# Reordering of the per-pair stages on the scalar, vector and tensor queues, and a pass-by-pass K/V projection

A Trainium2 kernel in raw Bass, reviewed for correctness before it was run.

## The reference

~~~python
import numpy as np
import jax
import jax.numpy as jnp
def _softmax(x, axis=-1):
    return jax.nn.softmax(x, axis=axis)
def _gelu(x):
    return jax.nn.gelu(x, approximate=True)
def _silu(x):
    return jax.nn.silu(x)
def _sigmoid(x):
    return jax.nn.sigmoid(x)
def _layernorm(x, axis=-1, eps=1e-05):
    m = jnp.mean(x, axis=axis, keepdims=True)
    v = jnp.var(x, axis=axis, keepdims=True)
    return (x - m) / jnp.sqrt(v + eps)
def _scatter_add(tgt, idx, src, axis=0):
    return tgt.at[idx].add(src)
def _segment_sum(src, seg, n):
    return jax.ops.segment_sum(src, seg, n)
kernel_name = 'mk_conv_seq_d1_conv_nchw512_r4_563306'
def setup_inputs(seed: int=0):
    np.random.seed(seed)
    _w = jnp.asarray
    def _rec_inputs():
        import jax
        import jax.numpy as jnp
        _gk = jax.random.key(seed)
        x = -0.000125 + 0.9999 * jax.random.normal(jax.random.fold_in(_gk, 1), (16, 128, 16, 16), jnp.float32)
        return x
    x = _rec_inputs()
    def _L0_conv_setup():
        import jax, jax.numpy as jnp
        import numpy as np
        B, C, H, W, HEADS = (16, 128, 16, 16, 8)
        EPS = 1e-05
        key = jax.random.key(seed)
        ks = jax.random.split(key, 5)
        s = C ** (-0.5)
        return {'x': jax.random.normal(ks[0], (B, C, H, W), dtype=jnp.float32), 'Wq': jax.random.normal(ks[1], (C, C), dtype=jnp.float32) * s, 'Wk': jax.random.normal(ks[2], (C, C), dtype=jnp.float32) * s, 'Wv': jax.random.normal(ks[3], (C, C), dtype=jnp.float32) * s, 'Wo': jax.random.normal(ks[4], (C, C), dtype=jnp.float32) * s, 'gamma': jnp.ones((C,), dtype=jnp.float32), 'beta': jnp.zeros((C,), dtype=jnp.float32)}
    _L0_conv_all = _L0_conv_setup()
    _L0_conv_in = {k: v for k, v in _L0_conv_all.items() if k in ('Wq', 'Wk', 'Wv', 'Wo', 'gamma', 'beta')}
    del _L0_conv_all
    return {'x': x, 'L0_conv_Wq': _L0_conv_in['Wq'], 'L0_conv_Wk': _L0_conv_in['Wk'], 'L0_conv_Wv': _L0_conv_in['Wv'], 'L0_conv_Wo': _L0_conv_in['Wo'], 'L0_conv_gamma': _L0_conv_in['gamma'], 'L0_conv_beta': _L0_conv_in['beta']}
def reference(x, L0_conv_Wq, L0_conv_Wk, L0_conv_Wv, L0_conv_Wo, L0_conv_gamma, L0_conv_beta):
    import jax
    import jax.numpy as jnp
    def _L0_conv_ref(x, Wq, Wk, Wv, Wo, gamma, beta):
        import jax, jax.numpy as jnp
        import numpy as np
        B, C, H, W, HEADS = (16, 128, 16, 16, 8)
        EPS = 1e-05
        Bb, Cc, Hh, Ww = x.shape
        d = Cc // HEADS
        n = Hh * Ww
        def proj(Wt):
            return jnp.einsum('oc,bchw->bohw', Wt, x).reshape(Bb, HEADS, d, n)
        q = proj(Wq)
        k = proj(Wk)
        v = proj(Wv)
        k = jax.nn.softmax(k, axis=-2)
        context = jnp.einsum('bhdn,bhen->bhde', k, v)
        out = jnp.einsum('bhdn,bhde->bhen', q, context)
        out = out.reshape(Bb, Cc, Hh, Ww)
        out = jnp.einsum('oc,bchw->bohw', Wo, out)
        y = out + x
        mean = jnp.mean(y, axis=(0, 2, 3), keepdims=True)
        var = jnp.var(y, axis=(0, 2, 3), keepdims=True)
        yn = (y - mean) * jax.lax.rsqrt(var + EPS)
        return yn * gamma[None, :, None, None] + beta[None, :, None, None]
    def _gn(v, G=32, eps=1e-05):
        B_, C_, H_, W_ = v.shape
        g = v.reshape(B_, G, C_ // G, H_, W_)
        m = jnp.mean(g, axis=(2, 3, 4), keepdims=True)
        s = jnp.var(g, axis=(2, 3, 4), keepdims=True)
        return ((g - m) / jnp.sqrt(s + eps)).reshape(v.shape)
    def _ln_c(v, eps=1e-06):
        m = jnp.mean(v, axis=1, keepdims=True)
        s = jnp.var(v, axis=1, keepdims=True)
        return (v - m) / jnp.sqrt(s + eps)
    def _ln_t(v, eps=1e-05):
        m = jnp.mean(v, axis=-1, keepdims=True)
        s = jnp.var(v, axis=-1, keepdims=True)
        return (v - m) / jnp.sqrt(s + eps)
    def _to_tokens(v):
        B_, C_, H_, W_ = v.shape
        return v.reshape(B_, C_, H_ * W_).transpose(0, 2, 1)
    def _from_tokens(t, like):
        B_, C_, H_, W_ = like.shape
        return t.transpose(0, 2, 1).reshape(B_, C_, H_, W_)
    x = _L0_conv_ref(x, L0_conv_Wq, L0_conv_Wk, L0_conv_Wv, L0_conv_Wo, L0_conv_gamma, L0_conv_beta)
    return x
_drawn_inputs = setup_inputs
def setup_inputs(seed=0):
    import zlib
    import numpy as np
    out = dict(_drawn_inputs(seed))
    spreads = {'L0_conv_gamma': (1.0, 0.2), 'L0_conv_beta': (0.0, 0.1)}
    factors = {}
    for name, (base, spread) in spreads.items():
        noise = np.random.default_rng([zlib.crc32(name.encode()), seed]).standard_normal(out[name].shape)
        drawn = base * np.exp(spread * noise) if base else spread * noise
        out[name] = jnp.asarray(drawn.astype(out[name].dtype))
    for name, factor in factors.items():
        out[name] = (out[name] * factor).astype(out[name].dtype)
    return out
~~~

## The kernel before

This version passed the check below.

~~~python
from contextlib import ExitStack
import concourse.bass as bass
from concourse import mybir
ALU = mybir.AluOpType
ACT = mybir.ActivationFunctionType
AX = mybir.AxisListType
F32 = mybir.dt.float32
F32R = mybir.dt.float32r
BF16 = mybir.dt.bfloat16
B = 16
C = 128
N = 256
HEADS = 8
D = C // HEADS
CH = N // 128
PAIRS = B // 2
PN = 2 * N
EPS = 1e-5
def attention_batchnorm(nc: bass.Bass, x, w, affine, out):
    with ExitStack() as ctx:
        def sb(name, shape, dt=F32):
            return ctx.enter_context(nc.sbuf_tensor(name, shape, dt))
        def ps(name, shape, dt=F32):
            return ctx.enter_context(nc.psum_tensor(name, shape, dt))
        def sem(name):
            return ctx.enter_context(nc.semaphore(name))
        w_sb = sb("w_sb", [C, 4 * C])
        wkv = w_sb[:, 0:2 * C]
        wq = w_sb[:, 2 * C:3 * C]
        woT = w_sb[:, 3 * C:4 * C]
        wkv_hi = sb("wkv_hi", [C, 2 * C], F32R)
        wkv_lo = sb("wkv_lo", [C, 2 * C], F32R)
        head_mask = sb("head_mask", [C, C])
        identity = sb("identity", [C, 2, C], BF16)
        gamma_beta = sb("gamma_beta", [C, 2])
        x_sb = sb("x_sb", [C, PAIRS, PN])
        y_sb = sb("y_sb", [C, PAIRS, PN])
        x_hi = sb("x_hi", [C, PAIRS, PN], F32R)
        x_lo = sb("x_lo", [C, PAIRS, PN], F32R)
        k_max = sb("k_max", [128, PAIRS, 2, CH * HEADS])
        probs = sb("probs", [128, PAIRS, 2 * CH, C])
        k_sum = sb("k_sum", [128, PAIRS, 2, CH * HEADS])
        k_inv = sb("k_inv", [128, PAIRS, 2, CH * HEADS])
        v_sb = sb("v_sb", [128, PAIRS, 2 * CH, C])
        ct_sb = sb("ct_sb", [C, PAIRS, 2, C])
        u_sb = sb("u_sb", [C, PAIRS, 2 * C])
        a_hi = sb("a_hi", [C, PAIRS, 2 * C], F32R)
        a_lo = sb("a_lo", [C, PAIRS, 2 * C], F32R)
        warm = sb("warm", [C, 512], BF16)
        stats = sb("stats", [C, PAIRS * 6])
        mean_var = sb("mean_var", [C, 2])
        eps = sb("eps", [C, 1])
        std = sb("std", [C, 1])
        rstd = sb("rstd", [C, 1])
        scale = sb("scale", [C, 1])
        shift = sb("shift", [C, 1])
        kv_ps = ps("kv_ps", [128, 2, 2 * CH, 2 * C])
        ct_ps = ps("ct_ps", [C, 512])
        u_ps = ps("u_ps", [C, 512])
        a_ps = ps("a_ps", [C, 512])
        y_ps = ps("y_ps", [C, PN])
        wkv_landed = sem("wkv_landed")
        wqo_landed = sem("wqo_landed")
        warm_set = sem("warm_set")
        eps_set = sem("eps_set")
        affine_landed = sem("affine_landed")
        x_landed = [sem(f"x_landed{i}") for i in range(6)]
        mask_zeroed = sem("mask_zeroed")
        consts_ready = sem("consts_ready")
        w_hi_ready = sem("w_hi_ready")
        w_lo_ready = sem("w_lo_ready")
        x_hi_ready = sem("x_hi_ready")
        x_lo_ready = sem("x_lo_ready")
        first_lo_ready = sem("first_lo_ready")
        kv_ready = sem("kv_ready")
        max_ready = sem("max_ready")
        shift_ready = sem("shift_ready")
        exp_ready = sem("exp_ready")
        sum_ready = sem("sum_ready")
        inv_ready = sem("inv_ready")
        probs_ready = sem("probs_ready")
        v_ready = sem("v_ready")
        ct_ready = sem("ct_ready")
        ct_masked = sem("ct_masked")
        u_ready = sem("u_ready")
        u_copied = sem("u_copied")
        a_ready = sem("a_ready")
        a_hi_ready = sem("a_hi_ready")
        a_lo_ready = sem("a_lo_ready")
        y_ready = sem("y_ready")
        y_copied = sem("y_copied")
        y_counted = sem("y_counted")
        aggregated = sem("aggregated")
        rstd_ready = sem("rstd_ready")
        scale_ready = sem("scale_ready")
        shift_final = sem("shift_final")
        std_ready = sem("std_ready")
        out_by_vector = sem("out_by_vector")
        out_by_scalar = sem("out_by_scalar")
        stored = sem("stored")
        PIECES = [(0, 1), (1, 2), (2, 4), (4, 6), (6, 8), (8, 16)]
        x_view = x_sb[:, :, :].rearrange("c p (b n) -> c (p b) n", n=N)
        y_view = y_sb[:, :, :].rearrange("c p (b n) -> c (p b) n", n=N)
        y_all = y_sb[:, :, :].rearrange("c p n -> c (p n)")
        BY_VECTOR = [(0, N), (N, PN), (PN, 2 * PN), (3 * PN, 4 * PN), (4 * PN, 5 * PN), (5 * PN, 6 * PN)]
        BY_SCALAR = [2, 7, 6]
        STORES = [(0, 1, 1, 0), (1, 4, 3, 0), (4, 6, 0, 1), (6, 8, 4, 0), (8, 12, 6, 0), (12, 16, 0, 3)]
        LAG_C, LAG_A, LAG_Y = 2, 3, 4
        WARM_UP = 7
        AHEAD = 3
        BY_POOL = 2
        def parts(p):
            return [(0, 1), (1, 2)] if p == 0 else [(0, 2)]
        def run_slots(*stages):
            for t in range(-2, PAIRS + 6):
                for stage, lag in stages:
                    if 0 <= t - lag < PAIRS:
                        stage(t - lag)
        block = ctx.enter_context(nc.Block())
        @block.sync
        def _(sp):
            sp.dma_start(w_sb[:, 0:2 * C], w[:, 0:2 * C]).then_inc(wkv_landed, 16)
            for i, (lo, hi) in enumerate(PIECES):
                sp.dma_start(x_view[:, lo:hi, :], x[lo:hi].rearrange("b c n -> c b n")).then_inc(x_landed[i], 16)
                if i == 3:
                    sp.dma_start(w_sb[:, 2 * C:4 * C], w[:, 2 * C:4 * C]).then_inc(wqo_landed, 16)
            sp.dma_start(gamma_beta[:, :], affine).then_inc(affine_landed, 16)
            for lo, hi, vector_steps, scalar_steps in STORES:
                if vector_steps:
                    sp.wait_ge(out_by_vector, vector_steps)
                if scalar_steps:
                    sp.wait_ge(out_by_scalar, scalar_steps)
                sp.dma_start(out[lo:hi].rearrange("b c n -> c b n"), y_view[:, lo:hi, :]).then_inc(stored, 16)
            sp.wait_ge(stored, 16 * len(STORES))
        @block.gpsimd
        def _(pool):
            nc.gpsimd.memset(head_mask[:, :], 1.0).then_inc(mask_zeroed, 1)
            nc.gpsimd.memset(identity[:, :, :], 0.0).then_inc(mask_zeroed, 1)
            pool.wait_ge(mask_zeroed, 2)
            blocks = head_mask[:, :].rearrange("p (h d) -> p h d", d=D)
            nc.gpsimd.affine_select(out=blocks, in_=blocks, compare_op=ALU.is_ge, fill=0.0, base=0,
                                    pattern=[[-D, HEADS], [0, D]], channel_multiplier=1).then_inc(mask_zeroed, 1)
            pool.wait_ge(mask_zeroed, 3)
            nc.gpsimd.affine_select(out=blocks, in_=blocks, compare_op=ALU.is_ge, fill=0.0, base=D - 1,
                                    pattern=[[D, HEADS], [0, D]], channel_multiplier=-1).then_inc(consts_ready, 1)
            nc.gpsimd.affine_select(out=identity[:, :, :], in_=identity[:, :, :], compare_op=ALU.not_equal,
                                    fill=1.0, base=0, pattern=[[0, 2], [-1, C]],
                                    channel_multiplier=1).then_inc(consts_ready, 1)
            def split_lo(p):
                pool.wait_ge(x_hi_ready, 2 * (p + 1))
                nc.gpsimd.tensor_tensor(x_lo[:, p, :], x_sb[:, p, :], x_hi[:, p, :].bitcast(F32),
                                        ALU.subtract).then_inc(x_lo_ready, 1)
            def normalise(p):
                for lo, hi in parts(p):
                    pool.wait_ge(inv_ready, 2 * p + hi)
                    inv = k_inv[:, p, lo:hi, :].rearrange("n i (g o) -> n (i g) o", o=1)
                    heads = probs[:, p, CH * lo:CH * hi].rearrange("n g (h d) -> n (g h) d", d=D)
                    nc.gpsimd.tensor_tensor(heads, heads, inv.to_broadcast([128, (hi - lo) * CH * HEADS, D]),
                                            ALU.mult).then_inc(probs_ready, hi - lo)
            for p in range(BY_POOL, AHEAD):
                split_lo(p)
            run_slots((normalise, 0), (lambda p: split_lo(p) if p >= AHEAD else None, -AHEAD))
        @block.scalar
        def _(act):
            def split_hi(p):
                for i, (lo, hi) in enumerate(PIECES):
                    if lo == 2 * p:
                        act.wait_ge(x_landed[i], 16)
                nc.scalar.activation(x_hi[:, p, :], x_sb[:, p, :], ACT.Copy).then_inc(x_hi_ready, 2)
            for image in range(2):
                act.wait_ge(x_landed[image], 16)
                px = slice(image * N, (image + 1) * N)
                nc.scalar.activation(x_hi[:, 0, px], x_sb[:, 0, px], ACT.Copy).then_inc(x_hi_ready, 1)
            for p in range(1, AHEAD):
                split_hi(p)
            def exponentials(p):
                for lo, hi in parts(p):
                    act.wait_ge(shift_ready, 2 * p + hi)
                    chunks = probs[:, p, CH * lo:CH * hi]
                    nc.scalar.activation(chunks, chunks, ACT.Exp).then_inc(exp_ready, hi - lo)
            def copy_values(p):
                for lo, hi in parts(p):
                    chunks = slice(CH * lo, CH * hi)
                    nc.scalar.activation(v_sb[:, p, chunks], kv_ps[:, p % 2, chunks, C:2 * C],
                                         ACT.Copy).then_inc(v_ready, hi - lo)
            def copy_u(p):
                act.wait_ge(u_ready, p + 1)
                nc.scalar.activation(u_sb[:, p, :], u_ps[:, 0:2 * C], ACT.Copy).then_inc(u_copied, 1)
            def split_a_hi(p):
                act.wait_ge(a_ready, p + 1)
                nc.scalar.activation(a_hi[:, p, :], a_ps[:, 0:2 * C], ACT.Copy).then_inc(a_hi_ready, 1)
            def copy_y(p):
                act.wait_ge(y_ready, p + 1)
                nc.scalar.activation(y_sb[:, p, :], y_ps[:, :], ACT.Copy).then_inc(y_copied, 1)
            def copy_y_but_last(p):
                if p < PAIRS - 1:
                    copy_y(p)
            run_slots((split_a_hi, LAG_A), (copy_u, LAG_C), (exponentials, 0), (copy_y_but_last, LAG_Y), (copy_values, 0),
                      (lambda p: split_hi(p) if p >= AHEAD else None, -AHEAD))
            act.wait_ge(aggregated, 1)
            nc.scalar.activation(std[:, :], mean_var[:, 1:2], ACT.Sqrt, bias=eps[:, 0:1]).then_inc(std_ready, 1)
            act.wait_ge(shift_final, 1)
            for p in BY_SCALAR:
                nc.scalar.activation(y_sb[:, p, :], y_sb[:, p, :] if p < PAIRS - 1 else y_ps[:, :], ACT.Identity,
                                     bias=shift[:, 0:1], scale=scale[:, 0:1]).then_inc(out_by_scalar, 1)
        @block.vector
        def _(dve):
            nc.vector.memset(warm[:, :], 0.0).then_inc(warm_set, 1)
            nc.vector.memset(eps[:, :], EPS).then_inc(eps_set, 1)
            dve.wait_ge(wkv_landed, 16)
            nc.vector.tensor_copy(wkv_hi[:, :], wkv).then_inc(w_hi_ready, 1)
            dve.wait_ge(w_hi_ready, 1)
            nc.vector.tensor_tensor(wkv_lo[:, :], wkv, wkv_hi[:, :].bitcast(F32), ALU.subtract).then_inc(w_lo_ready, 1)
            for p in range(BY_POOL):
                for lo, hi in parts(p):
                    dve.wait_ge(x_hi_ready, 2 * p + hi)
                    px = slice(lo * N, hi * N)
                    nc.vector.tensor_tensor(x_lo[:, p, px], x_sb[:, p, px], x_hi[:, p, px].bitcast(F32),
                                            ALU.subtract).then_inc(first_lo_ready, hi - lo)
            def keys(p, lo, hi):
                return kv_ps[:, p % 2, CH * lo:CH * hi, 0:C].rearrange("n g (h d) -> n g h d", d=D)
            def largest_keys(p):
                for lo, hi in parts(p):
                    dve.wait_ge(kv_ready, 2 * p + hi)
                    nc.vector.tensor_reduce(k_max[:, p, lo:hi, :], keys(p, lo, hi), AX.X, ALU.max
                                            ).then_inc(max_ready, hi - lo)
            def shift_keys(p):
                for lo, hi in parts(p):
                    dve.wait_ge(max_ready, 2 * p + hi)
                    largest = k_max[:, p, lo:hi, :].rearrange("n i (g h o) -> n (i g) h o", g=CH, o=1)
                    nc.vector.tensor_tensor(probs[:, p, CH * lo:CH * hi].rearrange("n g (h d) -> n g h d", d=D),
                                            keys(p, lo, hi), largest.to_broadcast([128, (hi - lo) * CH, HEADS, D]),
                                            ALU.subtract).then_inc(shift_ready, hi - lo)
            def sum_heads(p):
                for lo, hi in parts(p):
                    dve.wait_ge(exp_ready, 2 * p + hi)
                    nc.vector.tensor_reduce(k_sum[:, p, lo:hi, :],
                                            probs[:, p, CH * lo:CH * hi].rearrange("n g (h d) -> n (g h) d", d=D),
                                            AX.X, ALU.add).then_inc(sum_ready, hi - lo)
            def invert_sums(p):
                for lo, hi in parts(p):
                    dve.wait_ge(sum_ready, 2 * p + hi)
                    nc.vector.reciprocal(k_inv[:, p, lo:hi, :], k_sum[:, p, lo:hi, :]).then_inc(inv_ready, hi - lo)
            def mask_context(p):
                dve.wait_ge(ct_ready, p + 1)
                if p == 0:
                    dve.wait_ge(consts_ready, 2)
                nc.vector.tensor_tensor(ct_sb[:, p], ct_ps[:, 0:2 * C].rearrange("e (b d) -> e b d", b=2),
                                        head_mask[:, :].rearrange("e (o d) -> e o d", o=1).to_broadcast([C, 2, C]),
                                        ALU.mult).then_inc(ct_masked, 1)
            def split_a_lo(p):
                dve.wait_ge(a_hi_ready, p + 1)
                nc.vector.tensor_tensor(a_lo[:, p, :], a_ps[:, 0:2 * C], a_hi[:, p, :].bitcast(F32),
                                        ALU.subtract).then_inc(a_lo_ready, 1)
            def count_y(p):
                if p < PAIRS - 1:
                    dve.wait_ge(y_copied, p + 1)
                else:
                    dve.wait_ge(y_ready, p + 1)
                nc.vector.bn_stats(stats[:, p * 6:(p + 1) * 6], y_sb[:, p, :] if p < PAIRS - 1 else y_ps[:, :]
                                   ).then_inc(y_counted, 1)
            run_slots((largest_keys, 0), (mask_context, LAG_C), (shift_keys, 0), (split_a_lo, LAG_A), (count_y, LAG_Y + 1),
                      (sum_heads, 0), (invert_sums, 0))
            dve.wait_ge(y_counted, PAIRS)
            nc.vector.bn_aggr(mean_var[:, :], stats[:, :]).then_inc(aggregated, 1)
            dve.wait_ge(std_ready, 1)
            nc.vector.reciprocal(rstd[:, :], std[:, :]).then_inc(rstd_ready, 1)
            dve.wait_ge(rstd_ready, 1)
            dve.wait_ge(affine_landed, 16)
            nc.vector.tensor_tensor(scale[:, :], rstd[:, :], gamma_beta[:, 0:1], ALU.mult).then_inc(scale_ready, 1)
            dve.wait_ge(scale_ready, 1)
            nc.vector.scalar_tensor_tensor(out=shift[:, :], in0=mean_var[:, 0:1], scalar=scale[:, 0:1],
                                           in1=gamma_beta[:, 1:2], op0=ALU.mult, op1=ALU.subtract,
                                           reverse1=True).then_inc(shift_final, 1)
            dve.wait_ge(shift_final, 1)
            dve.wait_ge(y_copied, PAIRS - 1)
            for lo, hi in BY_VECTOR:
                seg = y_all[:, lo:hi]
                nc.vector.tensor_scalar(seg, seg, scale[:, 0:1], shift[:, 0:1], ALU.mult,
                                        ALU.add).then_inc(out_by_vector, 1)
        @block.tensor
        def _(pe):
            def project(p):
                if p == 0:
                    pe.wait_ge(w_lo_ready, 1)
                for image in range(2):
                    pe.wait_ge(x_hi_ready, 2 * p + image + 1 if p == 0 else 2 * (p + 1))
                    if p >= 2:
                        pe.wait_ge(v_ready, 2 * (p - 2) + parts(p - 2)[image * (p == 2)][1])
                    if p < BY_POOL:
                        pe.wait_ge(first_lo_ready, 2 * p + image + 1 if p == 0 else 2 * (p + 1))
                    else:
                        pe.wait_ge(x_lo_ready, p - BY_POOL + 1)
                    for g in range(CH * image, CH * image + CH):
                        px = slice(g * 128, (g + 1) * 128)
                        kv = kv_ps[:, p % 2, g, :]
                        nc.tensor.matmul(kv, x_hi[:, p, px], wkv_hi[:, :], start=True, stop=False)
                        nc.tensor.matmul(kv, x_hi[:, p, px], wkv_lo[:, :], start=False, stop=False)
                        last = nc.tensor.matmul(kv, x_lo[:, p, px], wkv_hi[:, :], start=False, stop=True)
                    last.then_inc(kv_ready, 1)
            def context(p):
                pe.wait_ge(probs_ready, 2 * (p + 1))
                pe.wait_ge(v_ready, 2 * (p + 1))
                if p >= 1:
                    pe.wait_ge(ct_masked, p)
                for image in range(2):
                    for g in range(CH):
                        last = nc.tensor.matmul(ct_ps[:, image * C:(image + 1) * C], v_sb[:, p, image * CH + g, :],
                                                probs[:, p, image * CH + g, :], start=(g == 0), stop=(g == CH - 1))
                last.then_inc(ct_ready, 1)
            def times_wo(p):
                if p == 0:
                    pe.wait_ge(wqo_landed, 16)
                pe.wait_ge(ct_masked, p + 1)
                if p >= 1:
                    pe.wait_ge(u_copied, p)
                for image in range(2):
                    last = nc.tensor.matmul(u_ps[:, image * C:(image + 1) * C], ct_sb[:, p, image, :], woT,
                                            start=True, stop=True)
                last.then_inc(u_ready, 1)
            def times_wq(p):
                if p >= 1:
                    pe.wait_ge(a_lo_ready, p)
                if p == 0:
                    pe.wait_ge(consts_ready, 2)
                nc.tensor.matmul(a_ps[:, 0:2 * C], identity[:, 0, :], identity[:, :, :].rearrange("c b o -> c (b o)"),
                                 start=True, stop=False)
                pe.wait_ge(u_copied, p + 1)
                nc.tensor.matmul(a_ps[:, 0:2 * C], wq, u_sb[:, p, :], start=False, stop=True).then_inc(a_ready, 1)
            def apply(p):
                pe.wait_ge(a_hi_ready, p + 1)
                if p >= 1:
                    pe.wait_ge(y_copied, p)
                def pass_over(a, xs, start, stop):
                    for image in range(2):
                        last = nc.tensor.matmul(y_ps[:, image * N:(image + 1) * N],
                                                a[:, p, image * C:(image + 1) * C], xs[:, p, image * N:(image + 1) * N],
                                                start=start and image == 0, stop=stop, skip_group_check=True)
                    return last
                pass_over(a_hi, x_hi, True, False)
                pass_over(a_hi, x_lo, False, False)
                pe.wait_ge(a_lo_ready, p + 1)
                last = pass_over(a_lo, x_hi, False, True)
                last.then_inc(y_ready, 1)
            pe.wait_ge(warm_set, 1)
            for _ in range(WARM_UP):
                nc.tensor.matmul(y_ps[:, :], warm[:, 0:C], warm[:, :], start=True, stop=True)
            run_slots((project, 0), (context, LAG_C), (times_wq, LAG_A), (apply, LAG_Y), (times_wo, LAG_C))
def kernel(x, L0_conv_Wq, L0_conv_Wk, L0_conv_Wv, L0_conv_Wo, L0_conv_gamma, L0_conv_beta):
    import numpy as np
    import concourse.bacc as bacc
    from concourse.bass_utils import run_bass_kernel_spmd
    x = np.asarray(x)
    shape = x.shape
    arrays = {
        "x_dram": np.ascontiguousarray(x).reshape(B, C, N),
        "w_dram": np.concatenate([np.asarray(L0_conv_Wk).T, np.asarray(L0_conv_Wv).T,
                                  np.asarray(L0_conv_Wq), np.asarray(L0_conv_Wo).T], axis=1),
        "affine_dram": np.stack([np.asarray(L0_conv_gamma), np.asarray(L0_conv_beta)], axis=1),
    }
    nc = bacc.Bacc("TRN2", target_bir_lowering=False, num_devices=1)
    args = [nc.dram_tensor(n, a.shape, mybir.dt.from_np(a.dtype), kind="ExternalInput").ap()
            for n, a in arrays.items()]
    args.append(nc.dram_tensor("out_dram", (B, C, N), F32, kind="ExternalOutput").ap())
    attention_batchnorm(nc, *args)
    result = run_bass_kernel_spmd(nc, [arrays], core_ids=[0])
    return result.results[0]["out_dram"].reshape(shape)
~~~

## The change

The projection should start its first pass as soon as the rounded halves `x_hi` and `wkv_hi` exist, and wait for each residual only before the pass that reads it. For this the two chunks of an image share one PSUM bank and are accumulated pass by pass. The softmax sums and reciprocals move one slot later on the vector queue and the exponentials move ahead of `copy_u`, so neither queue idles on the other. The last pair's `times_wq` and `apply` are issued after the slot loop, so that `apply` of pair 6 goes ahead of `times_wq` of pair 7.

~~~diff
--- before.py
+++ after.py
@@ -194,9 +194,9 @@
                 nc.scalar.activation(y_sb[:, p, :], y_ps[:, :], ACT.Copy).then_inc(y_copied, 1)
             def copy_y_but_last(p):
                 if p < PAIRS - 1:
                     copy_y(p)
-            run_slots((split_a_hi, LAG_A), (copy_u, LAG_C), (exponentials, 0), (copy_y_but_last, LAG_Y), (copy_values, 0),
+            run_slots((split_a_hi, LAG_A), (exponentials, 0), (copy_u, LAG_C), (copy_y_but_last, LAG_Y), (copy_values, 0),
                       (lambda p: split_hi(p) if p >= AHEAD else None, -AHEAD))
             act.wait_ge(aggregated, 1)
             nc.scalar.activation(std[:, :], mean_var[:, 1:2], ACT.Sqrt, bias=eps[:, 0:1]).then_inc(std_ready, 1)
             act.wait_ge(shift_final, 1)
@@ -258,10 +258,10 @@
                 else:
                     dve.wait_ge(y_ready, p + 1)
                 nc.vector.bn_stats(stats[:, p * 6:(p + 1) * 6], y_sb[:, p, :] if p < PAIRS - 1 else y_ps[:, :]
                                    ).then_inc(y_counted, 1)
-            run_slots((largest_keys, 0), (mask_context, LAG_C), (shift_keys, 0), (split_a_lo, LAG_A), (count_y, LAG_Y + 1),
-                      (sum_heads, 0), (invert_sums, 0))
+            run_slots((largest_keys, 0), (sum_heads, 1), (mask_context, LAG_C), (invert_sums, 1), (shift_keys, 0),
+                      (split_a_lo, LAG_A), (count_y, LAG_Y + 1))
             dve.wait_ge(y_counted, PAIRS)
             nc.vector.bn_aggr(mean_var[:, :], stats[:, :]).then_inc(aggregated, 1)
             dve.wait_ge(std_ready, 1)
             nc.vector.reciprocal(rstd[:, :], std[:, :]).then_inc(rstd_ready, 1)
@@ -281,24 +281,28 @@
         @block.tensor
         def _(pe):
             def project(p):
                 if p == 0:
-                    pe.wait_ge(w_lo_ready, 1)
+                    pe.wait_ge(w_hi_ready, 1)
                 for image in range(2):
-                    pe.wait_ge(x_hi_ready, 2 * p + image + 1 if p == 0 else 2 * (p + 1))
+                    in_halves = 2 * p + (image + 1 if p == 0 else 2)
+                    pe.wait_ge(x_hi_ready, in_halves)
                     if p >= 2:
-                        pe.wait_ge(v_ready, 2 * (p - 2) + parts(p - 2)[image * (p == 2)][1])
+                        pe.wait_ge(v_ready, 2 * (p - 2) + (image + 1 if p == 2 else 2))
+                    def pass_over(xs, ws, start, stop):
+                        for g in range(CH * image, CH * image + CH):
+                            last = nc.tensor.matmul(kv_ps[:, p % 2, g, :], xs[:, p, g * 128:(g + 1) * 128], ws[:, :],
+                                                    start=start and g == CH * image, stop=stop, skip_group_check=True)
+                        return last
+                    pass_over(x_hi, wkv_hi, True, False)
+                    if p == 0:
+                        pe.wait_ge(w_lo_ready, 1)
+                    pass_over(x_hi, wkv_lo, False, False)
                     if p < BY_POOL:
-                        pe.wait_ge(first_lo_ready, 2 * p + image + 1 if p == 0 else 2 * (p + 1))
+                        pe.wait_ge(first_lo_ready, in_halves)
                     else:
                         pe.wait_ge(x_lo_ready, p - BY_POOL + 1)
-                    for g in range(CH * image, CH * image + CH):
-                        px = slice(g * 128, (g + 1) * 128)
-                        kv = kv_ps[:, p % 2, g, :]
-                        nc.tensor.matmul(kv, x_hi[:, p, px], wkv_hi[:, :], start=True, stop=False)
-                        nc.tensor.matmul(kv, x_hi[:, p, px], wkv_lo[:, :], start=False, stop=False)
-                        last = nc.tensor.matmul(kv, x_lo[:, p, px], wkv_hi[:, :], start=False, stop=True)
-                    last.then_inc(kv_ready, 1)
+                    pass_over(x_lo, wkv_hi, False, True).then_inc(kv_ready, 1)
             def context(p):
                 pe.wait_ge(probs_ready, 2 * (p + 1))
                 pe.wait_ge(v_ready, 2 * (p + 1))
                 if p >= 1:
@@ -344,9 +348,12 @@
                 last.then_inc(y_ready, 1)
             pe.wait_ge(warm_set, 1)
             for _ in range(WARM_UP):
                 nc.tensor.matmul(y_ps[:, :], warm[:, 0:C], warm[:, :], start=True, stop=True)
-            run_slots((project, 0), (context, LAG_C), (times_wq, LAG_A), (apply, LAG_Y), (times_wo, LAG_C))
+            run_slots((project, 0), (context, LAG_C), (lambda p: times_wq(p) if p < PAIRS - 1 else None, LAG_A),
+                      (lambda p: apply(p) if p < PAIRS - 1 else None, LAG_Y), (times_wo, LAG_C))
+            times_wq(PAIRS - 1)
+            apply(PAIRS - 1)
 def kernel(x, L0_conv_Wq, L0_conv_Wk, L0_conv_Wv, L0_conv_Wo, L0_conv_gamma, L0_conv_beta):
     import numpy as np
     import concourse.bacc as bacc
     from concourse.bass_utils import run_bass_kernel_spmd
~~~

## The check

The check is the build for the chip, then a run in the instruction-level simulator with its race detector on. The run must end, and the outputs must be finite and agree with the reference within bounds. The ways it can end:

A. it passes
B. a data race: two accesses to the same memory (SBUF, PSUM or DRAM) that nothing orders, a PSUM bank conflict among them
C. a semaphore race: a wait that different increments can meet, or an increment or clear that is not ordered with a wait and can change what the wait sees
D. deadlock or hang: instructions wait on each other for ever, whether the build finds the cycle, the simulator stops, or the run times out
E. NaN or inf turns up in an output or on the way
F. wrong values: finite, but they differ from the reference by more than the check allows
G. a read of memory that was never written or still holds another tile's data, or an access out of bounds
H. the build refuses the kernel: no space, an operand or instruction that the hardware rules do not allow, or a check of the builder such as low-precision accumulation
I. the chip stops the program with an error

## The review, before the run

**PSUM accumulation in `project` (least trusted place).** Both chunks of an image are now open together, and only the first gets `start=start and g == CH * image`.
- A chunk is 256 fp32, or 1 KiB. `kv_ps` is four whole banks, so g = 0,1 fill one bank and g = 2,3 the next.
- The start at g = 0 or g = 2 clears the written-bits of the whole bank over all four quadrants (the Trainium skill, "PSUM — Partial Sum Buffer"). The second chunk's first matmul then overwrites its own 256 columns. Passes two and three add.
- A start on both chunks would also have worked in pass one, because the second clear would only make the first chunk's pass two overwrite; that is exactly what the code avoids.
- The old `apply` already uses the idiom, with two 256-column halves of `y_ps`, `start and image == 0` and `skip_group_check=True` on F32R operands, and that version passed.
- NaN left in unwritten `kv_ps` is overwritten, not added to.

**Reuse of the `kv_ps` banks.** `project(p)` writes the banks of pair p-2 after `v_ready >= 2*(p-2) + (image + 1 if p == 2 else 2)`.
- For p = 2 this is 1 then 2, and for p = 3 it is 4, as before.
- `copy_values` follows `exponentials` on the scalar queue. That waits for `shift_ready`, which follows both vector reads of the keys. One wait therefore covers all three readers.
- Starting before `x_lo_ready` drops no ordering the bank needed.
- `largest_keys(p+1)` may overlap `copy_values(p)`, but `p % 2` puts them in different banks.

**Projection operands.**
- `w_hi_ready` covers `wkv_hi`, and `w_lo_ready` is waited for before the `wkv_lo` pass.
- `in_halves` is 1, 2 for pair 0, 4 for pair 1 and 6 for pair 2. It matches `x_hi_ready`, and `first_lo_ready` totals 4.
- `x_lo_ready` is 1 for pair 2, from the pool's first `split_lo`.
- `kv_ready` still rises once per image, on the last matmul.

**Softmax buffers.** `probs`, `k_max`, `k_sum` and `k_inv` are indexed by pair, so lag 1 reuses nothing. The chain `exp_ready`, `sum_ready`, `inv_ready`, `probs_ready` is intact, and `sum_ready` still guards the read after write on the vector engine.

**Deadlock, slot t.**
- PE runs project(t), context(t-2), times_wq(t-3), apply(t-4), times_wo(t-2).
- `context(t-2)` needs `normalise(t-2)`, hence `invert_sums(t-2)` in vector slot t-1. Ahead of it stands `mask_context(t-3)`, which needs `context(t-3)` in PE slot t-1.
- `times_wo(t-2)` needs `mask_context(t-2)` in vector slot t. That sits behind `largest_keys(t)`, fed by project(t) earlier in the PE slot, and `sum_heads(t-1)`, fed by scalar slot t-1.
- `exponentials(t)` needs `shift_keys(t)`, which needs nothing from scalar slot t. `copy_u(t-2)` behind it is only needed by PE slot t+1.
- The pool's `split_lo(t)` is queued after `normalise(t-3)`, which needs vector slot t-2. It arrives before project(t) without a cycle.

**Tail.**
- PE slot 10 does `apply(6)`, which needs scalar and vector slot 9 only. Then come `times_wq(7)` and `apply(7)`.
- `times_wq(7)` needs `a_lo_ready >= 7` and `u_copied >= 8`, both met by slot 9.
- Scalar slot 10 runs `split_a_hi(7)`, then `copy_y(6)`, matching that order. `apply(7)` then finds `a_hi_ready` 8, `y_copied` 7 and `a_lo_ready` 8.
- `count_y(7)` falls in slot 12, inside the range to 13. `sum_heads(7)` falls in slot 8.

**Other PSUM tiles.** `ct_ps`, `u_ps`, `a_ps` and `y_ps` keep their waits (`ct_masked`, `u_copied`, `a_lo_ready`, `y_copied`). Their reads by two engines remain ordered.

**Semaphores.** Each compute counter is still raised by one engine, in program order. `w_hi_ready` gains a second waiter only, and nothing is cleared.

**Numerics and build.** Each element sums the same three products in the same order. Shapes, dtypes and allocations are unchanged.

Chances: A 92%, B 2%, C 1%, D 2%, E 0.5%, F 1%, G 0.5%, H 0.5%, I 0.5%.

Forecast: A

## The result

The version passed the check.

## Which parts matter

Each of these was run through the same check:

- the change without its part at lines 198 to 198 (from `run_slots((split_a_hi, LAG_A), (copy_u, LAG_C), (exponentials, 0), (co`) of the kernel before: passed the check
- the change without its part at lines 262 to 263 (from `run_slots((largest_keys, 0), (mask_context, LAG_C), (shift_keys, 0), (`) of the kernel before: passed the check
- the change without its part at lines 285 to 300 (from `pe.wait_ge(w_lo_ready, 1)`) of the kernel before: passed the check

## Why

**One start per bank in the projection.** Each chunk of `kv_ps` is 256 fp32 columns, so two chunks fill one 2 KiB bank. Every PSUM tensor is a whole number of banks and together they take 16 KiB, so chunks 0,1 and 2,3 share banks exactly.

The new inner `pass_over` keeps both chunks open across three passes and sets `start=start and g == CH * image`. Only the first matmul in each bank clears the written-bits. The neighbour's first matmul overwrites its own columns, and the later passes add to both.

Two small slips would have broken this (not run):
- A start on both chunks would clear chunk 0's bits after its first product was stored. Its second pass would then overwrite `x_hi` times `wkv_hi`, leaving finite wrong keys and values.
- A start on `g == 0` alone would leave the second image's bank uncleared, so that its first matmul, already for pair 0, would depend on leftover written-bits.

**Late waits.** Each pass follows the wait for its operand: `x_hi_ready` and `w_hi_ready`, then `w_lo_ready`, then `first_lo_ready` or `x_lo_ready`. Reuse of the bank is guarded by `v_ready` before the first pass. `copy_values` sits behind `exponentials` on the scalar queue, and `exponentials` waits for `shift_ready`. So `v_ready` also covers the two vector reads of the keys. Moving `exponentials` further forward keeps that order.

**Sums one slot later.** In vector slot t the order is `largest_keys(t)`, `sum_heads(t-1)`, `mask_context(t-2)`, `invert_sums(t-1)`, `shift_keys(t)`. `mask_context(t-2)` needs `context(t-2)`, which needs `normalise(t-2)`, which needs `invert_sums(t-2)`. That reciprocal was issued in slot t-1, earlier in the vector queue.

A lag of 2 for both softmax stages would deadlock (not run). In slot 2, `mask_context(0)` would stand before `invert_sums(0)` on the vector queue and wait for `ct_ready`, which cannot rise without that later reciprocal. The buffers are indexed by pair, so the lag reuses no storage.

**Scalar order.** `exponentials(t)` depends on vector slot t. That depends on `project(t)` and `context(t-2)`, both ahead of `times_wq` and `times_wo` in the tensor slot. Neither needs `copy_u(t-2)`, which now follows `exponentials(t)`.

**Tail.** Tensor slot 10 now issues `apply(6)`, and `times_wq(7)` and `apply(7)` follow the loop. `apply(6)` needs only scalar and vector work of slot 9. Scalar slot 10 runs `split_a_hi(7)` and then `copy_y(6)`, the reverse of the tensor order `apply(6)`, `times_wq(7)`. No cycle follows, because `times_wq(7)` does not wait for `copy_y(6)`; only `apply(7)`, issued after it, does. Swapping the two calls after the loop would deadlock (not run): `apply(7)` waits for `a_hi_ready` 8, which needs `a_ready` 8 from the later `times_wq(7)`.

**What the runs decide.** The version passes whole, and also with the scalar, vector or projection part left out, one at a time. Passing the check therefore does not need any one of those three to accompany the other changes. No run leaves out the tail part, so whether the other changes need it was not tested. No run shows whether the reordering saves time.

## On a chip

No chip run is shown. The Trainium skill's "PSUM — Partial Sum Buffer" supports the one-start-per-bank idiom for disjoint columns on trn2, and since the first matmul in each bank sets start, leftover written-bits should do no harm. Nothing shown settles the speed, or how F32R products round on silicon.

## The review in hindsight

The forecast was right. Two steps decided it: working out that two 1 KiB chunks fill one bank and that a single start serves both, and following the slots far enough to see `invert_sums(t-2)` issued in vector slot t-1, ahead of `mask_context(t-2)`.

One sentence is muddled: "A start on both chunks would also have worked in pass one, because the second clear would only make the first chunk's pass two overwrite". Pass one alone would look right, but that overwrite loses the main product, so it describes a wrong-values fault and not a harmless alternative. The sentence ends by saying the code avoids it, so the conclusion stands. The words "matching that order" in the tail are also loose: the scalar queue serves `times_wq(7)` before `apply(6)`, while the tensor queue issues `apply(6)` first. That reversal causes no cycle, so the verdict stands there too.

The statement that `kv_ps` is four whole banks was made without showing that it starts on a bank boundary. The declared sizes support it, since all the PSUM tensors are multiples of 2 KiB. The new accumulation depends on this alignment; the old one finished each chunk before opening the next.

## What to carry to other kernels

When an accumulation loop is turned from chunk by chunk to pass by pass, count the groups open at once in each PSUM bank and 32-partition quadrant and, where they use disjoint columns, let only the first matmul of that round there carry the start flag; the Trainium skill says a second start makes the first group's next matmul overwrite, with no error. When a stage moves to a later slot, write out each in-order queue over the slots the lags span, follow each wait to the instruction that meets it and to everything ahead of that instruction on its queue, and look for a path back to the waiting instruction. When a wait moves next to the operand it guards, check whether it also guarded reuse of a buffer and which remaining wait does so.
